# A change to a kernel

A Trainium2 kernel in raw Bass. Each change is traced through the code before it is run; then its result is given, and at the end why.

## The inputs

From the reference program:

~~~python
kernel_name = 'mk_recurrent_d2_jaxref_r8_5e4010'
~~~

The reference program's inputs, by name, type and shape:

~~~text
L0_attn_inputs: float32 [8, 1024, 128]
L0_attn_ln1_scale: float32 [128]
L0_attn_ln1_bias: float32 [128]
L0_attn_Wq: float32 [128, 16, 8]
L0_attn_bq: float32 [16, 8]
L0_attn_Wk: float32 [128, 16, 8]
L0_attn_bk: float32 [16, 8]
L0_attn_Wv: float32 [128, 16, 8]
L0_attn_bv: float32 [16, 8]
L0_attn_Wo: float32 [16, 8, 128]
L0_attn_bo: float32 [128]
L0_attn_ln2_scale: float32 [128]
L0_attn_ln2_bias: float32 [128]
L0_attn_W1: float32 [128, 512]
L0_attn_b1: float32 [512]
L0_attn_W2: float32 [512, 128]
L0_attn_b2: float32 [128]
L0_ffn_ln_gamma: float32 [128]
L0_ffn_ln_beta: float32 [128]
L0_ffn_abel_w: float32 [128, 128]
L0_ffn_abel_b: float32 [128]
L0_ffn_moe_gate_w: float32 [128, 8]
L0_ffn_moe_gate_b: float32 [8]
L0_ffn_ew1: float32 [8, 128, 256]
L0_ffn_eb1: float32 [8, 256]
L0_ffn_ew2: float32 [8, 256, 128]
L0_ffn_eb2: float32 [8, 128]
L0_ffn_gens: float32 [3, 128, 128]
L0_ffn_gc_w: float32 [256, 1]
L0_ffn_gc_b: float32 [1]
L1_attn_nu_log: float32 [32]
L1_attn_theta_log: float32 [32]
L1_attn_B_re: float32 [32, 128]
L1_attn_B_im: float32 [32, 128]
L1_attn_C_re: float32 [128, 32]
L1_attn_C_im: float32 [128, 32]
L1_attn_D_mat: float32 [128, 128]
L1_attn_W1: float32 [128, 512]
L1_attn_W2: float32 [512, 128]
L1_attn_res_logit: float32 []
L1_ffn_gate_w: float32 [128, 8]
L1_ffn_gate_b: float32 [8]
L1_ffn_rw1: float32 [8, 128, 256]
L1_ffn_rb1: float32 [8, 256]
L1_ffn_rw2: float32 [8, 128, 256]
L1_ffn_rb2: float32 [8, 256]
L1_ffn_rw3: float32 [8, 256, 128]
L1_ffn_rb3: float32 [8, 128]
L1_ffn_sw1: float32 [2, 128, 256]
L1_ffn_sb1: float32 [2, 256]
L1_ffn_sw2: float32 [2, 128, 256]
L1_ffn_sb2: float32 [2, 256]
L1_ffn_sw3: float32 [2, 256, 128]
L1_ffn_sb3: float32 [2, 128]
~~~

## The kernel

This version passes the check below. Parts that the changes do not touch are left out, as marked.

~~~python
from contextlib import ExitStack
import numpy as np
import concourse.bass as bass
from concourse import mybir
F32 = mybir.dt.float32
F32R = mybir.dt.float32r
I32 = mybir.dt.int32
ALU = mybir.AluOpType
ACT = mybir.ActivationFunctionType
AX = mybir.AxisListType
P = 128
B, S, D = 8, 1024, 128
T = S // P
C = 512
NC = S // C
TC = C // P
E = 8
NS = 2
HC = 2
MC = 4
KEPS = 0.001
# ... lines 22 to 32 left out
RING = 6
SPLIT_RING = 3
# ... lines 35 to 49 left out
STAGES = [_s for _j in sorted(HOOKS) for _s in HOOKS[_j]]
EARLY = [_s for _s in STAGES if _s.split(".")[0] in ("NL", "NZ", "ZA", "TA", "TF", "FS", "GA", "RX", "WT", "KV", "KVA", "Q")]
NEXT = [_s for _s in EARLY if _s.split(".")[0] not in ("NL", "NZ", "ZA", "FS", "RX")]
MISC = [_s for _s in STAGES if _s not in EARLY and _s.split(".")[0] not in
        ("LN2", "EV", "MIX", "SA", "PA", "LN3", "RY", "YS", "G1", "S1", "SB", "PB")]
# ... lines 55 to 71 left out
LAST = {kc: max(j for j in range(NH) if HIDDEN[j][:2] == kc) for kc in ACC}
FIRST = {kc: min(j for j in range(NH) if HIDDEN[j][:2] == kc) for kc in ACC}
VECS = {}
# ... lines 75 to 78 left out
    VECS[_name] = _n
    _n += _w
NVEC = _n
# ... lines 82 to 87 left out
DOWN = {"E0": 0, "E1": E * HC}
NDOWN = (2 * E + NS) * HC
MATS = ["wkv", "wkv_", "wq", "wo", "gca", "gcm", "bin", "cin", "dm"]
NMAT = len(MATS)
CONST = {"ident": (0, 128), "mask": (128, 128), "fold": (256, 128), "tie": (384, 64), "turn": (448, 1),
         "csign": (449, 1), "isign": (450, 1)}
NCONST = 451
def constants():
# ... lines 96 to 105 left out
    sel = np.zeros((2 * E, E, P), np.float32)
    for k in e:
        sel[k, k] = sel[k + E, k] = 1.0
    steps = np.broadcast_to(np.arange(S, dtype=np.float32), (P, S))
# ... lines 110 to 115 stand in the diff
    def __init__(self, sem, per, start=0):
        self.s, self.per, self.start = sem, per, start
    def at(self, i, k):
        i, ahead = i if isinstance(i, tuple) else (i, 0)
        return i * self.per + (self.start + ahead * self.per + k)
EXP_C = [1.9875691500E-4, 1.3981999507E-3, 8.3334519073E-3, 4.1665795894E-2, 1.6666665459E-1, 5.0000001201E-1]
def parts_of_inverse_two_pi(n):
    two_pi = 2 * 314159265358979323846264338327950288419716939937510582097494
    x = (10 ** 59 << 200) // two_pi
    out = []
    for _ in range(n):
        drop = x.bit_length() - 12
        part = (x >> drop) << drop
        out.append(float(part) * 2.0 ** -200)
        x -= part
    return out
def fused_kernel(nc, x, wpack, wdown, mats, vecs, rows, gates, ebias, gens, consts, sel, steps, out):
    with ExitStack() as ctx:
        def sb(name, shape, dt=F32):
            return ctx.enter_context(nc.sbuf_tensor(name, shape, dt))
        def sem(name, per=0, start=0):
            return Count(ctx.enter_context(nc.semaphore(name)), per, start)
        whi = sb("whi", [P, NW, P], F32R)
        wlo = sb("wlo", [P, NW, P], F32R)
        down = sb("down", [P, NDOWN, P])
        mat = sb("mat", [P, NMAT, P])
        vec = sb("vec", [P, NVEC])
# ... lines 143 to 145 left out
        con = sb("con", [P, NCONST])
        selr = sb("selr", [2 * E, E, P], F32R)
        rot = sb("rot", [P, P])
        table = sb("table", [P, S])
        x_tm = sb("x_tm", [P, T, D])
        zn = sb("zn", [P, T, D])
        za = sb("za", [P, T, D])
        zb = sb("zb", [P, T, D])
        aT = sb("aT", [P, NC, C])
        fhi = sb("fhi", [P, NC, C], F32R)
        flo = sb("flo", [P, NC, C], F32R)
        nT = sb("nT", [P, NC, C])
        kv = sb("kv", [P, T * 257])
        qT = sb("qT", [P, NC, C])
        sT = sb("sT", [P, NC, C])
        abT = sb("abT", [P, NC, C])
# ... lines 162 to 164 left out
        hid = sb("hid", [P, RING, C])
# ... lines 166 to 169 left out
        mv = sb("mv", [P, T, 2])
        va = sb("va", [P, 2, T])
        ra = sb("ra", [P, 2, T])
        rt = sb("rt", [P, 2, T])
        r1 = sb("r1", [P, 1, T])
        lg = sb("lg", [P, T, E])
        lw = sb("lw", [P, T, 2 * E])
        cmp1, cmp2 = (qT[:, 0, h * 256:(h + 1) * 256].rearrange("p (t e j) -> p t e j", e=E, j=E) for h in range(2))
        rank, wt = (qT[:, 1, h * 32:(h + 1) * 32].rearrange("p (t e) -> p t e", e=E) for h in range(2))
        top = qT[:, 1, 64:128].rearrange("p (t n) -> p t n", n=8)
        nmv = sb("nmv", [P, T, 2])
        nva, nra, nrt, nr1 = (sb(n, [P, w, T]) for n, w in (("nva", 2), ("nra", 2), ("nrt", 1), ("nr1", 1)))
        power = sb("power", [P, 1])
        pause = sb("pause", [P, 12])
        sm = sb("sm", [P, 4, T])
        one = sb("one", [P, 80])
        kvt = kv[:].rearrange("p (t n) -> p t n", n=257)
        tmp = [kv[:, q * C:(q + 1) * C] for q in range(4)]
        ident, mask, fold = con[:, 0:128], con[:, 128:256], con[:, 256:384]
        tie = con[:, 384:448].rearrange("p (a e j) -> p a e j", a=1, e=E)
        def flat(t):
            return t[:].rearrange("p a b -> p (a b)")
        def col(name, k=0):
            return vec[:, VECS[name] + k:VECS[name] + k + 1]
        ps = [ctx.enter_context(nc.psum_tensor(f"bank{n}", [P, C], F32)) for n in range(8)]
        acc_bank, wb_bank, up_bank, misc_bank, next_bank = ps[0], ps[1], ps[2:6], ps[6], ps[7]
        ld_down = sem("ld_down")
        ld_con = sem("ld_con")
        ld_w = [sem(f"ld_w{r}") for r in range(2)]
        w_hi, stage_used = sem("w_hi"), sem("stage_used")
# ... lines 200 to 206 stand in the diff
        up_read = [sem(f"up_read{b}", NUP // 4) for b in range(4)]
        misc_full, misc_read = sem("misc_full", len(MISC)), sem("misc_read", len(MISC), 1)
        next_full, next_read = sem("next_full", len(NEXT)), sem("next_read", len(NEXT))
        acc_read = sem("acc_read", len(ACC))
        wb_full = sem("wb_full", n_wb)
        hid_prod, hid_hi, hid_lo = sem("hid_prod", NPROD), sem("hid_hi", NSPLIT), sem("hid_lo", NSPLIT)
        hid_used = sem("hid_used", NH)
        vector_step, vector_early = sem("vector_step", N_VECTOR_STEPS), sem("vector_early", N_VECTOR_EARLY)
        pool_step, pool_early = sem("pool_step", N_POOL_STEPS), sem("pool_early", N_POOL_EARLY)
        next_moments, zn_ready, zb_ready, za_ready = (sem(n, 1) for n in ("next_moments", "zn_ready", "zb_ready", "za_ready"))
        f_hi, f_lo = sem("f_hi", NC), sem("f_lo", NC)
        phi_k = sem("phi_k", T // 2)
        margin_ready, margin_tanh = sem("margin_ready", 1), sem("margin_tanh", 1)
        ranked0, ranked1 = sem("ranked0", NC), sem("ranked1", NC)
        weights0_ready, weights1_ready = sem("weights0_ready", NC), sem("weights1_ready", NC)
        moments2, moments3 = sem("moments2", NC), sem("moments3", NC)
        y2_ready, y2_hi, y2_lo = sem("y2_ready", NC), sem("y2_hi", NC), sem("y2_lo", NC)
        ffn_ready, ffn_tanh, g0_ready = sem("ffn_ready", NC), sem("ffn_tanh", NC), sem("g0_ready", NC)
        p0_ready, z3_ready, n3_hi = sem("p0_ready", NC), sem("z3_ready", NC), sem("n3_hi", NC)
        logits_ready, exp_ready = sem("logits_ready", NC), sem("exp_ready", NC)
# ... lines 227 to 235 stand in the diff
            order, read = (NEXT, next_read) if name in NEXT else (MISC, misc_read)
            eng.wait_ge(read.s, read.at(i, order.index(name) + 1))
        def slice_complete(eng, i, j):
# ... lines 239 to 246 left out
        def acc_out(eng, i, kind, c):
            eng.wait_ge(acc_read.s, acc_read.at(i, ACC.index((kind, c)) + 1))
        def bank_of(eng, i, name):
            if name in NEXT:
                eng.wait_ge(next_full.s, next_full.at(i, NEXT.index(name) + 1))
                return next_bank, next_read.s
            eng.wait_ge(misc_full.s, misc_full.at(i, MISC.index(name) + 1))
            return misc_bank, misc_read.s
        def mlp_input(kind, c):
            return (ghi[:], glo[:]) if kind[0] == "M" else (fhi[:, c, :], flo[:, c, :])
# ... lines 257 to 264 stand in the diff
                n = min(8, NW - 8 * g)
                if g >= 2:
                    sp.wait_ge(stage_used.s, g - 1)
# ... lines 268 to 274 stand in the diff
                    read_out(sp, i, f"TQ.{c}")
                    sp.dma_start(ov[i][:, c * TC:(c + 1) * TC, :], x_tm[:, c * TC:(c + 1) * TC, :]).then_inc(stored.s, 16)
            with sp.Fori(0, B - 1) as i:
                sp.wait_ge(misc_full.s, misc_full.at(i, MISC.index("TX.1") + 1))
                sp.wait_ge(y2_ready.s, y2_ready.at(i, NC))
                sp.dma_start(zn[:], xv[i + 1]).then_inc(z_loaded.s, 16)
                store(i)
                sp.wait_ge(stored.s, stored.at(i, 16 * NC))
                sp.dma_start(x_tm[:], xv[i + 1]).then_inc(x_loaded.s, 16)
            store(B - 1)
            sp.wait_ge(stored.s, 16 * NC * B)
# ... lines 286 to 291 stand in the diff
            def step(ins):
# ... lines 293 to 298 stand in the diff
                step(g.tensor_tensor(c_(o), c_(a), c_(b), ALU.subtract))
            def mul(o, a, b):
                step(g.tensor_tensor(c_(o), c_(a), c_(b), ALU.mult))
            def lin(o, a, scale, shift=0.0):
                step(g.tensor_scalar(c_(o), c_(a), float(scale), float(shift), ALU.mult, ALU.add))
# ... lines 304 to 323 left out
            def constant(o, value):
                step(g.memset(c_(o), float(value)))
            def near(value):
                hi = float(np.float32(value))
                return hi, float(value) - hi
            def top12(value):
# ... lines 330 to 335 stand in the diff
            step(g.tensor_scalar(c_(12), c_(12), MAGIC, -MAGIC, ALU.add, ALU.add))
            lin(12, 12, -0.25)
            add(12, H, 12)
            p1, rest = top12(2 * np.pi)
            p2, p3 = top12(rest)
            lin(13, 12, p1)
# ... lines 342 to 350 left out
            ZH, ZL, ZA, ZB = 22, 23, 24, 25
# ... lines 352 to 417 left out
            MX, MN, Y, Q = 41, 42, 43, 44
# ... lines 419 to 451 left out
            mul(Q, Q, Q)
            lin(Q, Q, -1.0, 1.0)
            step(g.tensor_scalar(c_(Q), c_(Q), 0.0, None, ALU.max))
# ... lines 455 to 561 stand in the diff
                for s in STAGES:
                    if s not in EARLY:
                        stage_pool(s, i, do)
# ... lines 565 to 606 stand in the diff
                read = next_read if name in NEXT else misc_read
                if n or not isinstance(i, int) or i:
                    pe.wait_ge(read.s, read.at(i, n))
                return bank
            def filled(name, last):
                last.then_inc(next_full.s if name in NEXT else misc_full.s, 1)
            def transposes(name, i, src, c):
                bank = take(name, i)
                for t in range(TC):
                    last = tr(bank[:, t * P:(t + 1) * P], src[:, c * TC + t, :], ident)
                filled(name, last)
            def back(name, i, src, c):
                bank = take(name, i)
                for t in range(TC):
                    last = tr(bank[:, t * P:(t + 1) * P], src[:, c, t * P:(t + 1) * P], ident)
# ... lines 622 to 639 left out
            def early(s, n, i):
                base, c = s.split(".")[0], int(s[-1])
                if base == "TA":
                    pe.wait_ge(za_ready.s, za_ready.at(n, 1))
                    transposes(s, n, za, c)
                elif base == "TF":
                    pe.wait_ge(zb_ready.s, zb_ready.at(n, 1))
                    transposes(s, n, zb, c)
                elif base == "KV":
                    bank = take(s, n)
                    for h in range(2):
                        t = 2 * c + h
                        last = mm(bank[:, h * 256:(h + 1) * 256], nT[:, t // TC, (t % TC) * P:(t % TC + 1) * P],
                                  mat[:, 0:2, :].rearrange("p a b -> p (a b)"), start=True, stop=True)
                    filled(s, last)
                elif base == "GA":
                    logits(s, n, sT, range(T), 0)
                elif base == "WT":
                    pe.wait_ge(weights0_ready.s, weights0_ready.at(n, c + 1))
                    turn_weights(s, n, c)
                elif base == "KVA":
                    pe.wait_ge(phi_k.s, phi_k.at(n, T // 2))
                    bank = take(s, n)
                    for t in range(T):
                        last = mm(bank[:, 0:129], kvt[:, t, 0:P], kvt[:, t, P:257], start=(t == 0), stop=(t == T - 1))
                    filled(s, last)
                elif base == "Q":
                    filled(s, mm(take(s, n)[:], mat[:, 2, :], nT[:, c, :], start=True, stop=True))
# ... lines 668 to 748 left out
            def down_project(j, i):
# ... lines 750 to 756 left out
                if kind[0] == "M":
# ... lines 758 to 760 left out
                    ins = three(acc_bank[:], w, (hhi[:, m % SPLIT_RING, :], hlo[:, m % SPLIT_RING, :]), first, last)
                else:
                    slice_complete(pe, i, j)
                    ins = mm(acc_bank[:], down[:, DOWN[kind] + e * HC + k, :], hid[:, j % RING, :], start=first, stop=last)
                ins.then_inc(hid_used.s, 1)
            def batch(i, more):
                for j in range(NSLOT):
# ... lines 768 to 772 left out
                        broadcast(j, i)
                    for s in HOOKS.get(j, []):
                        if s not in EARLY:
# ... lines 776 to 783 stand in the diff
        @block.scalar
        def _(act):
            a_ = nc.scalar.activation
            for g in range(NSTAGE):
                n = min(8, NW - 8 * g)
# ... lines 789 to 797 stand in the diff
                    bank, read = bank_of(act, n, s)
                    a_(nT[:, c, :], bank[:], ACT.Identity, scale=col("ln1s"), bias=col("ln1b")).then_inc(read, 1)
                elif base == "TF":
                    if i is not None:
                        act.wait_ge(y_lo.s, y_lo.at(i, c + 1))
                    bank, read = bank_of(act, n, s)
                    a_(sT[:, c, :], bank[:], ACT.Identity, scale=col("gam"), bias=col("bet")).then_inc(read, 1)
                elif base == "FS":
                    read_out(act, n, f"TF.{c}")
                    if i is not None:
                        act.wait_ge(up_full.s, up_full.at(i, UP_OF[LAST["E1", c]] + 2))
                    a_(fhi[:, c, :], sT[:, c, :], ACT.Copy).then_inc(f_hi.s, 1)
                elif base == "GA":
                    act.wait_ge(margin_ready.s, margin_ready.at(n, 1))
                    a_(sm[:, 1, :], sm[:, 0, :], ACT.Tanh, scale=0.5).then_inc(margin_tanh.s, 1)
                elif base == "WT":
                    bank, read = bank_of(act, n, s)
                    a_(wT[:, c, :], bank[0:2 * E, :], ACT.Copy).then_inc(read, 1)
# ... lines 816 to 878 left out
            def high(j, i):
# ... lines 880 to 885 left out
                a_(hhi[:, m % SPLIT_RING, :], hid[:, j % RING, :], ACT.Copy).then_inc(hid_hi.s, 1)
            def batch(i, more):
                for j in range(NSLOT):
# ... lines 889 to 892 left out
                    for s in HOOKS.get(j, []):
                        if s not in EARLY:
                            stage_act(s, i)
                        elif more:
# ... lines 897 to 902 stand in the diff
        @block.vector
        def _(dve):
            v = nc.vector
            count = [0]
            def one_(n, w=1):
                return one[:, n:n + w]
            low_parts = [0]
            def low_part():
                g = low_parts[0]
                low_parts[0] += 1
                n = min(8, NW - 8 * g)
                dve.wait_ge(w_hi.s, g + 1)
                v.tensor_tensor(wlo[:, 8 * g:8 * g + n, :], stage[g % 2][:, 0:n, :],
                                whi[:, 8 * g:8 * g + n, :].bitcast(F32), ALU.subtract).then_inc(stage_used.s, 1)
            def pro(ins):
                count[0] += 1
                ins.then_inc(setup_step.s, 1)
                dve.wait_ge(setup_step.s, count[0])
                if count[0] % 8 == 0 and low_parts[0] < NSTAGE:
                    low_part()
            def rounded(dst, src):
                pro(v.tensor_scalar(dst, src, MAGIC, -MAGIC, ALU.add, ALU.add))
            nc_ = [0]
            def expm_step(ins):
                nc_[0] += 1
                ins.then_inc(expm_ready.s, 1)
# ... lines 929 to 962 stand in the diff
                rounded(f, t)
                pro(v.tensor_tensor(r, f, t, ALU.is_gt))
                pro(v.tensor_tensor(f, f, r, ALU.subtract))
                pro(v.tensor_scalar(r, f, 0.693359375, None, ALU.mult))
                pro(v.tensor_tensor(r, src, r, ALU.subtract))
                pro(v.tensor_scalar(z, f, -2.12194440e-4, None, ALU.mult))
                pro(v.tensor_tensor(r, r, z, ALU.subtract))
                pro(v.tensor_tensor(z, r, r, ALU.mult))
                pro(v.tensor_scalar(y, r, EXP_C[0], EXP_C[1], ALU.mult, ALU.add))
                for c in EXP_C[2:]:
                    pro(v.tensor_tensor(y, y, r, ALU.mult))
                    pro(v.tensor_scalar(y, y, c, None, ALU.add))
                pro(v.tensor_tensor(y, y, z, ALU.mult))
                pro(v.tensor_tensor(y, y, r, ALU.add))
                pro(v.tensor_scalar(y, y, 1.0, None, ALU.add))
# ... lines 978 to 1029 stand in the diff
                    done[0] += 1
                    ins.then_inc(sem_.s, 1)
                    dve.wait_ge(sem_.s, sem_.at(i, done[0]))
                return do, done
            def wide(t, n):
                return t.unsqueeze(len(t.shape)).to_broadcast([*t.shape, n])
            def ranks(do, c):
                q = lg[:, c * TC:(c + 1) * TC, :]
# ... lines 1038 to 1053 left out
            def early(s, n, i, do):
# ... lines 1055 to 1068 left out
                elif base == "GA":
# ... lines 1070 to 1074 left out
                    for t in range(T):
                        last = v.max(top[:, t, :], lg[:, t, :])
                    do(last)
                    v.tensor_tensor(sm[:, 0, :], top[:, :, 0], top[:, :, 1], ALU.subtract).then_inc(margin_ready.s, 1)
                elif base == "RX":
                    if c:
                        dve.wait_ge(weights0_ready.s, weights0_ready.at(n, c))
                    ranks(do, c)
                    v.tensor_scalar(wt, rank, 0.0, None, ALU.is_equal)
                    v.tensor_scalar(cmp1[:, 0, 0:TC, :], rank, 1.0, None, ALU.is_equal).then_inc(ranked0.s, 1)
                elif base == "KVA":
                    bank, read = bank_of(dve, n, s)
                    v.tensor_tensor(kvb[:, 0, :], bank[:, 0:P], mask, ALU.mult)
                    v.tensor_scalar(kvb[:, 1, :], mask, bank[:, P:P + 1], None, ALU.mult).then_inc(read, 1)
                elif base == "Q":
                    bank, read = bank_of(dve, n, s)
# ... lines 1091 to 1096 stand in the diff
                if base == "DEN":
                    bank, read = bank_of(dve, i, s)
                    v.reciprocal(tmp[c], bank[:]).then_inc(read, 1)
                elif base == "NUM":
                    bank, read = bank_of(dve, i, s)
                    read_out(dve, i, f"DEN.{c}")
                    v.tensor_tensor(qT[:, c, :], bank[:], tmp[c], ALU.mult).then_inc(read, 1)
# ... lines 1104 to 1206 left out
            def batch(i, more):
                do, done = steps_of(vector_step, i)
                do_early, done_early = steps_of(vector_early, (i, 1))
                for j in range(NSLOT):
# ... lines 1211 to 1214 left out
                    for s in HOOKS.get(j, []):
                        if s not in EARLY:
                            stage_dve(s, i, do)
# ... lines 1218 to 1226 stand in the diff
def kernel(**inputs):
    import numpy as _np
    import concourse.bacc as _bacc
# ... lines 1230 to 1237 left out
    def down(w):
# ... lines 1239 to 1266 left out
    gens = cat([_np.transpose(g, (1, 0, 2)), _np.transpose(g, (2, 0, 1))], axis=1)
    consts, sel, steps = constants()
# ... lines 1269 to 1272 left out
    args = [nc.dram_tensor(k, v.shape, F32, kind="ExternalInput").ap() for k, v in arrays.items()]
    args.append(nc.dram_tensor("y_out", (B, S, D), F32, kind="ExternalOutput").ap())
# ... lines 1275 to 1277 left out
~~~

## The check

Each version is built for the chip and then run in the instruction-level simulator with its race detector on. The run must end, and the outputs must be finite and agree with the reference within bounds. A version can fail by a data race, a semaphore race, a deadlock, NaN or inf, wrong values, a read of memory that it has not written, or a refusal by the build. The simulator fills memory that was never written with NaN and refuses most reads of bytes that still belong to an earlier tile. The race detector takes semaphore waits and drains, with what follows from them, as order. Queue order serves between TensorE's matmuls and transposes, except in the row-tile case below; on another engine it does not order a compute instruction's write after an earlier compute instruction's read, whatever the distance. It also counts as data races, when nothing orders them, two engines on one PSUM bank and 32-partition quadrant, reads included; two matmuls from different row tiles of one tiling mode into one bank and quadrant; and two Pool instructions in which different Q7 cores both read or both write the same 16 partitions, the cores being counted from each operand's start partition. A wait on an engine's compute instruction covers its earlier compute instructions. Most reads of SBUF or PSUM bytes last written under another tensor's name are refused, padding included.

## Change 1, to the kernel above

~~~diff
--- before.py
+++ after.py
@@ -110,6 +110,7 @@
     return c, sel.reshape(2 * E, E * P), np.ascontiguousarray(steps)
 EXPM_TERMS = 9
 EXPM_SQUARINGS = 4
+EXPM_STEPS = EXPM_TERMS + EXPM_SQUARINGS + 2
 N_VECTOR_STEPS, N_VECTOR_EARLY = 22, 11
 N_POOL_STEPS, N_POOL_EARLY = 20, 13
 class Count:
@@ -200,7 +201,7 @@
         setup_step, expm_ready, expm_product = sem("setup_step"), sem("expm_ready"), sem("expm_product")
         turns_ready, sines_ready = sem("turns_ready"), sem("sines_ready")
         turns_of_lambda, gamma_step, table_ready = sem("turns_of_lambda"), sem("gamma_step"), sem("table_ready")
-        setup_done = sem("setup_done")
+        setup_done, power_set = sem("setup_done"), sem("power_set")
         x_loaded, stored = sem("x_loaded", 16), sem("stored", 16 * NC)
         z_loaded = sem("z_loaded", 16)
         up_full = sem("up_full", NUP)
@@ -227,9 +228,11 @@
         v_ready = sem("v_ready", NC)
         y_hi, y_lo, g1_ready, p1_ready = sem("y_hi", NC), sem("y_lo", NC), sem("g1_ready", NC), sem("p1_ready", NC)
         NSTAGE = (NW + 7) // 8
-        stage = [kv[:, h * 1024:(h + 1) * 1024].rearrange("p (m n) -> p m n", n=P) for h in range(2)]
+        stage = [flat(hid)[:, h * 1024:(h + 1) * 1024].rearrange("p (m n) -> p m n", n=P) for h in range(2)]
+        sel_f = flat(hid)[0:2 * E, 2048:3072]
+        steps_, turns, turns_ = flat(x_tm), kv[:, 0:S], kv[:, S:2 * S]
         gen = flat(aT)[:, 0:6 * P].rearrange("p (k n) -> p k n", n=P)
-        xp = flat(nT).rearrange("p (k n) -> p k n", n=P)
+        xp = flat(abT).rearrange("p (k n) -> p k n", n=P)
         xv = x.rearrange("b (t p) d -> b p t d", p=P)
         ov = out.rearrange("b (t p) d -> b p t d", p=P)
         def read_out(eng, i, name):
@@ -257,8 +260,9 @@
         block = ctx.enter_context(nc.Block())
         @block.sync
         def _(sp):
+            sp.dma_start(zn[:], xv[0]).then_inc(z_loaded.s, 16)
             loads = ((con[:], consts), (vec[:], vecs), (row[:], rows), (gate[:], gates), (eb[:], ebias), (mat[:], mats),
-                     (gen, gens), (flat(zn), steps), (flat(zb)[0:2 * E], sel))
+                     (gen, gens), (steps_, steps), (sel_f, sel))
             for dst, src in loads:
                 sp.dma_start(dst, src).then_inc(ld_con.s, 16)
             for g in range(NSTAGE):
@@ -268,7 +272,6 @@
                 sp.dma_start(stage[g % 2][:, 0:n, :], wpack[:, 8 * g:8 * g + n, :]).then_inc(ld_w[g % 2].s, 16)
             sp.dma_start(down[:], wdown).then_inc(ld_down.s, 16)
             sp.wait_ge(setup_done.s, 2)
-            sp.dma_start(zn[:], xv[0]).then_inc(z_loaded.s, 16)
             sp.dma_start(x_tm[:], xv[0]).then_inc(x_loaded.s, 16)
             def store(i):
                 for c in range(NC):
@@ -286,6 +289,107 @@
         @block.gpsimd
         def _(pool):
             g = nc.gpsimd
+            g.memset(power[:], -0.5).then_inc(power_set.s, 1)
+            pool.wait_ge(power_set.s, 1)
+            def wide(t, n):
+                return t.unsqueeze(len(t.shape)).to_broadcast([*t.shape, n])
+            def rsqrt(o, a):
+                e = power[:]
+                for _ in range(len(a.shape) - 2):
+                    e = e.unsqueeze(1)
+                return g.tensor_tensor(o, a, e.to_broadcast(list(a.shape)), ALU.pow)
+            def steps_of(sem_, i):
+                done = [0]
+                def do(ins):
+                    done[0] += 1
+                    ins.then_inc(sem_.s, 1)
+                    pool.wait_ge(sem_.s, sem_.at(i, done[0]))
+                return do, done
+            holds = [0]
+            def hold():
+                k = 1 + holds[0] % 11
+                holds[0] += 1
+                g.tensor_tensor(pause[:, k:k + 1], power[:], power[:], ALU.add)
+            def scalars(*args):
+                hold()
+                return g.tensor_scalar(*args)
+            def scaled(dst, src, tiles, scale, sem_):
+                for t in tiles:
+                    last = g.tensor_scalar(dst[:, t, :], src[:, t, :], scale[:, t:t + 1], None, ALU.mult)
+                last.then_inc(sem_.s, 1)
+            def normalise(dst, src, tiles, m, r):
+                hold()
+                for t in tiles:
+                    last = g.tensor_scalar(dst[:, t, :], src[:, t, :], m[:, t, 0:1], r[:, 0, t:t + 1],
+                                           ALU.subtract, ALU.mult)
+                return last
+            def split_weights(do, c, sem_):
+                hi = lw[:, c * TC:(c + 1) * TC, 0:E]
+                do(scalars(hi.bitcast(F32R), wt, 1.0, 0.0, ALU.mult, ALU.add))
+                g.tensor_tensor(lw[:, c * TC:(c + 1) * TC, E:2 * E], wt, hi, ALU.subtract).then_inc(sem_.s, 1)
+            def early(s, n, i, do):
+                base = s.split(".")[0]
+                if base == "NZ":
+                    var = nmv[:, :, 1]
+                    pool.wait_ge(next_moments.s, next_moments.at(n, 1))
+                    do(scalars(nva[:, 0, :], var, 1.0, 1e-5, ALU.mult, ALU.add))
+                    do(rsqrt(nr1[:, 0, :], nva[:, 0, :]))
+                    normalise(zn, zn, range(T), nmv, nr1).then_inc(zn_ready.s, 1)
+                    do(g.tensor_tensor(nrt[:, 0, :], nr1[:, 0, :], nr1[:, 0, :], ALU.mult))
+                    do(g.tensor_tensor(nrt[:, 0, :], nrt[:, 0, :], var, ALU.mult))
+                    scalars(nva[:, 0, :], nrt[:, 0, :], 1.0, 1e-6, ALU.mult, ALU.add)
+                    do(g.tensor_scalar(nva[:, 1, :], nrt[:, 0, :], 1.0, 1e-5, ALU.mult, ALU.add))
+                    do(rsqrt(nra[:], nva[:]))
+                    if i is not None:
+                        pool.wait_ge(misc_full.s, misc_full.at(i, MISC.index("TY.1") + 1))
+                    hold()
+                    scaled(zb, zn, range(T), nra[:, 1, :], zb_ready)
+                elif base == "ZA":
+                    if i is not None:
+                        pool.wait_ge(misc_full.s, misc_full.at(i, MISC.index("T3.1") + 1))
+                        hold()
+                    scaled(za, zn, range(T), nra[:, 0, :], za_ready)
+                elif base == "KV":
+                    h = int(s[-1])
+                    read_out(pool, n, s)
+                    scalars(kvt[:, 2 * h:2 * h + 2, 0:P], kvt[:, 2 * h:2 * h + 2, 0:P], 0.0, KEPS, ALU.max,
+                                    ALU.add).then_inc(phi_k.s, 1)
+                elif base == "RX":
+                    c, q = int(s[-1]), cmp1[:, 0, 0:TC, :]
+                    if c == 0:
+                        pool.wait_ge(margin_tanh.s, margin_tanh.at(n, 1))
+                        scalars(sm[:, 2, :], sm[:, 1, :], 0.5, 0.5, ALU.mult, ALU.add)
+                        do(g.tensor_scalar(sm[:, 3, :], sm[:, 1, :], -0.5, 0.5, ALU.mult, ALU.add))
+                    pool.wait_ge(ranked0.s, ranked0.at(n, c + 1))
+                    g.tensor_tensor(wt, wt, wide(sm[:, 2, c * TC:(c + 1) * TC], E), ALU.mult)
+                    do(g.tensor_tensor(q, q, wide(sm[:, 3, c * TC:(c + 1) * TC], E), ALU.mult))
+                    do(g.tensor_tensor(wt, wt, q, ALU.add))
+                    split_weights(do, c, weights0_ready)
+            def stage_pool(s, i, do):
+                base, c = s.split(".")[0], int(s[-1])
+                tiles = range(c * TC, (c + 1) * TC)
+                if base in ("LN2", "LN3"):
+                    ready, eps, dst, src, sem_ = ((moments2, 1e-6, zb, zn, y2_ready) if base == "LN2" else
+                                                  (moments3, 1e-5, za, x_tm, z3_ready))
+                    t0 = c * TC
+                    pool.wait_ge(ready.s, ready.at(i, c + 1))
+                    do(scalars(va[:, 0, t0:t0 + TC], mv[:, t0:t0 + TC, 1], 1.0, eps, ALU.mult, ALU.add))
+                    do(rsqrt(r1[:, 0, t0:t0 + TC], va[:, 0, t0:t0 + TC]))
+                    normalise(dst, src, tiles, mv, r1).then_inc(sem_.s, 1)
+                elif base == "MIX":
+                    read_out(pool, i, f"GT.{c}")
+                    g.tensor_tensor(tmp[0], tmp[1], abT[:, c, :], ALU.subtract)
+                    do(scalars(tmp[2], tmp[2], 0.5, 0.5, ALU.mult, ALU.add))
+                    do(g.tensor_tensor(tmp[0], tmp[0], tmp[2], ALU.mult))
+                    do(g.tensor_tensor(tmp[0], tmp[0], abT[:, c, :], ALU.add))
+                    g.tensor_tensor(tmp[1], tmp[0], aT[:, c, :], ALU.add).then_inc(ffn_ready.s, 1)
+                    pool.wait_ge(ffn_tanh.s, ffn_tanh.at(i, c + 1))
+                    do(scalars(tmp[2], tmp[2], 1.0, 1.0, ALU.mult, ALU.add))
+                    g.tensor_tensor(abT[:, c, :], tmp[2], tmp[1], ALU.mult).then_inc(g0_ready.s, 1)
+                elif base == "RY":
+                    pool.wait_ge(ranked1.s, ranked1.at(i, c + 1))
+                    do(g.tensor_tensor(wt, rank, lg[:, c * TC:(c + 1) * TC, :], ALU.mult))
+                    split_weights(do, c, weights1_ready)
             count = [0]
             def c_(n):
                 return one[:, n:n + 1]
@@ -293,6 +397,9 @@
                 count[0] += 1
                 ins.then_inc(gamma_step.s, 1)
                 pool.wait_ge(gamma_step.s, count[0])
+                k, off = divmod(count[0] - GAMMA_FIRST, GAMMA_EVERY)
+                if off == 0 and 0 <= k < len(between):
+                    early(between[k], 0, None, do_first)
             def add(o, a, b):
                 step(g.tensor_tensor(c_(o), c_(a), c_(b), ALU.add))
             def sub(o, a, b):
@@ -330,6 +437,11 @@
                 t = np.float32(np.float32(value) * np.float32(4097.0))
                 hi = np.float32(t - np.float32(t - np.float32(value)))
                 return float(hi), float(value) - float(hi)
+            do_first, _ = steps_of(pool_early, 0)
+            POOL_EARLY = [s for s in EARLY if s.split(".")[0] in ("NZ", "ZA", "KV", "RX")]
+            for s in POOL_EARLY[:2]:
+                early(s, 0, None, do_first)
+            between, GAMMA_FIRST, GAMMA_EVERY = POOL_EARLY[2:], 60, 12
             pool.wait_ge(turns_of_lambda.s, 1)
             H, L = 7, 8
             lin(12, H, 4.0)
@@ -455,107 +567,6 @@
             constant(12, 0.5)
             step(g.tensor_tensor(c_(13), c_(Q), c_(12), ALU.pow))
             g.tensor_tensor(c_(13), c_(13), con[:, 450:451], ALU.mult).then_inc(table_ready.s, 1)
-            step(g.memset(power[:], -0.5))
-            pool.wait_ge(setup_done.s, 2)
-            def wide(t, n):
-                return t.unsqueeze(len(t.shape)).to_broadcast([*t.shape, n])
-            def rsqrt(o, a):
-                e = power[:]
-                for _ in range(len(a.shape) - 2):
-                    e = e.unsqueeze(1)
-                return g.tensor_tensor(o, a, e.to_broadcast(list(a.shape)), ALU.pow)
-            def steps_of(sem_, i):
-                done = [0]
-                def do(ins):
-                    done[0] += 1
-                    ins.then_inc(sem_.s, 1)
-                    pool.wait_ge(sem_.s, sem_.at(i, done[0]))
-                return do, done
-            holds = [0]
-            def hold():
-                k = 1 + holds[0] % 11
-                holds[0] += 1
-                g.tensor_tensor(pause[:, k:k + 1], power[:], power[:], ALU.add)
-            def scalars(*args):
-                hold()
-                return g.tensor_scalar(*args)
-            def scaled(dst, src, tiles, scale, sem_):
-                for t in tiles:
-                    last = g.tensor_scalar(dst[:, t, :], src[:, t, :], scale[:, t:t + 1], None, ALU.mult)
-                last.then_inc(sem_.s, 1)
-            def normalise(dst, src, tiles, m, r):
-                hold()
-                for t in tiles:
-                    last = g.tensor_scalar(dst[:, t, :], src[:, t, :], m[:, t, 0:1], r[:, 0, t:t + 1],
-                                           ALU.subtract, ALU.mult)
-                return last
-            def split_weights(do, c, sem_):
-                hi = lw[:, c * TC:(c + 1) * TC, 0:E]
-                do(scalars(hi.bitcast(F32R), wt, 1.0, 0.0, ALU.mult, ALU.add))
-                g.tensor_tensor(lw[:, c * TC:(c + 1) * TC, E:2 * E], wt, hi, ALU.subtract).then_inc(sem_.s, 1)
-            def early(s, n, i, do):
-                base = s.split(".")[0]
-                if base == "NZ":
-                    var = nmv[:, :, 1]
-                    pool.wait_ge(next_moments.s, next_moments.at(n, 1))
-                    do(scalars(nva[:, 0, :], var, 1.0, 1e-5, ALU.mult, ALU.add))
-                    do(rsqrt(nr1[:, 0, :], nva[:, 0, :]))
-                    normalise(zn, zn, range(T), nmv, nr1).then_inc(zn_ready.s, 1)
-                    do(g.tensor_tensor(nrt[:, 0, :], nr1[:, 0, :], nr1[:, 0, :], ALU.mult))
-                    do(g.tensor_tensor(nrt[:, 0, :], nrt[:, 0, :], var, ALU.mult))
-                    scalars(nva[:, 0, :], nrt[:, 0, :], 1.0, 1e-6, ALU.mult, ALU.add)
-                    do(g.tensor_scalar(nva[:, 1, :], nrt[:, 0, :], 1.0, 1e-5, ALU.mult, ALU.add))
-                    do(rsqrt(nra[:], nva[:]))
-                    if i is not None:
-                        pool.wait_ge(misc_full.s, misc_full.at(i, MISC.index("TY.1") + 1))
-                    hold()
-                    scaled(zb, zn, range(T), nra[:, 1, :], zb_ready)
-                elif base == "ZA":
-                    if i is not None:
-                        pool.wait_ge(misc_full.s, misc_full.at(i, MISC.index("T3.1") + 1))
-                        hold()
-                    scaled(za, zn, range(T), nra[:, 0, :], za_ready)
-                elif base == "KV":
-                    h = int(s[-1])
-                    read_out(pool, n, s)
-                    scalars(kvt[:, 2 * h:2 * h + 2, 0:P], kvt[:, 2 * h:2 * h + 2, 0:P], 0.0, KEPS, ALU.max,
-                                    ALU.add).then_inc(phi_k.s, 1)
-                elif base == "RX":
-                    c, q = int(s[-1]), cmp1[:, 0, 0:TC, :]
-                    if c == 0:
-                        pool.wait_ge(margin_tanh.s, margin_tanh.at(n, 1))
-                        scalars(sm[:, 2, :], sm[:, 1, :], 0.5, 0.5, ALU.mult, ALU.add)
-                        do(g.tensor_scalar(sm[:, 3, :], sm[:, 1, :], -0.5, 0.5, ALU.mult, ALU.add))
-                    pool.wait_ge(ranked0.s, ranked0.at(n, c + 1))
-                    g.tensor_tensor(wt, wt, wide(sm[:, 2, c * TC:(c + 1) * TC], E), ALU.mult)
-                    do(g.tensor_tensor(q, q, wide(sm[:, 3, c * TC:(c + 1) * TC], E), ALU.mult))
-                    do(g.tensor_tensor(wt, wt, q, ALU.add))
-                    split_weights(do, c, weights0_ready)
-            def stage_pool(s, i, do):
-                base, c = s.split(".")[0], int(s[-1])
-                tiles = range(c * TC, (c + 1) * TC)
-                if base in ("LN2", "LN3"):
-                    ready, eps, dst, src, sem_ = ((moments2, 1e-6, zb, zn, y2_ready) if base == "LN2" else
-                                                  (moments3, 1e-5, za, x_tm, z3_ready))
-                    t0 = c * TC
-                    pool.wait_ge(ready.s, ready.at(i, c + 1))
-                    do(scalars(va[:, 0, t0:t0 + TC], mv[:, t0:t0 + TC, 1], 1.0, eps, ALU.mult, ALU.add))
-                    do(rsqrt(r1[:, 0, t0:t0 + TC], va[:, 0, t0:t0 + TC]))
-                    normalise(dst, src, tiles, mv, r1).then_inc(sem_.s, 1)
-                elif base == "MIX":
-                    read_out(pool, i, f"GT.{c}")
-                    g.tensor_tensor(tmp[0], tmp[1], abT[:, c, :], ALU.subtract)
-                    do(scalars(tmp[2], tmp[2], 0.5, 0.5, ALU.mult, ALU.add))
-                    do(g.tensor_tensor(tmp[0], tmp[0], tmp[2], ALU.mult))
-                    do(g.tensor_tensor(tmp[0], tmp[0], abT[:, c, :], ALU.add))
-                    g.tensor_tensor(tmp[1], tmp[0], aT[:, c, :], ALU.add).then_inc(ffn_ready.s, 1)
-                    pool.wait_ge(ffn_tanh.s, ffn_tanh.at(i, c + 1))
-                    do(scalars(tmp[2], tmp[2], 1.0, 1.0, ALU.mult, ALU.add))
-                    g.tensor_tensor(abT[:, c, :], tmp[2], tmp[1], ALU.mult).then_inc(g0_ready.s, 1)
-                elif base == "RY":
-                    pool.wait_ge(ranked1.s, ranked1.at(i, c + 1))
-                    do(g.tensor_tensor(wt, rank, lg[:, c * TC:(c + 1) * TC, :], ALU.mult))
-                    split_weights(do, c, weights1_ready)
             def batch(i, more):
                 do, done = steps_of(pool_step, i)
                 do_early, done_early = steps_of(pool_early, (i, 1))
@@ -565,42 +576,30 @@
                     elif more:
                         early(s, (i, 1), i, do_early)
                 assert done[0] == N_POOL_STEPS and done_early[0] in (0, N_POOL_EARLY), ("pool", done, done_early)
-            do, _ = steps_of(pool_early, 0)
-            for s in EARLY:
-                early(s, 0, None, do)
+            pool.wait_ge(setup_done.s, 2)
             with pool.Fori(0, B - 1) as i:
                 batch(i, True)
             batch(B - 1, False)
         @block.tensor
         def _(pe):
             mm, tr = nc.tensor.matmul, nc.tensor.transpose
-            pe.wait_ge(ld_con.s, 16 * 9)
-            n = 0
-            for step in range(EXPM_TERMS - 1):
-                n += 1
-                pe.wait_ge(expm_ready.s, n)
-                for m in range(3):
-                    last = mm(ps[0][:, m * P:(m + 1) * P], gen[:, 3 + m, :], xp[:, m, :], start=True, stop=True)
+            def expm_products(n):
+                pe.wait_ge(expm_ready.s, n + 1)
+                if n < EXPM_TERMS - 1:
+                    for m in range(3):
+                        last = mm(ps[0][:, m * P:(m + 1) * P], gen[:, 3 + m, :], xp[:, m, :], start=True, stop=True)
+                elif n == EXPM_TERMS - 1:
+                    for m in range(3):
+                        last = tr(ps[1][:, m * P:(m + 1) * P], xp[:, m, :], ident)
+                elif n < EXPM_TERMS + EXPM_SQUARINGS:
+                    for m in range(3):
+                        mm(ps[0][:, m * P:(m + 1) * P], xp[:, 3 + m, :], xp[:, m, :], start=True, stop=True)
+                        last = mm(ps[1][:, m * P:(m + 1) * P], xp[:, m, :], xp[:, 3 + m, :], start=True, stop=True)
+                elif n == EXPM_TERMS + EXPM_SQUARINGS:
+                    last = mm(ps[0][:, 0:P], xp[:, 1, :], xp[:, 3, :], start=True, stop=True)
+                else:
+                    last = mm(ps[0][:, 0:P], xp[:, 6, :], xp[:, 2, :], start=True, stop=True)
                 last.then_inc(expm_product.s, 1)
-            n += 1
-            pe.wait_ge(expm_ready.s, n)
-            for m in range(3):
-                last = tr(ps[1][:, m * P:(m + 1) * P], xp[:, m, :], ident)
-            last.then_inc(expm_product.s, 1)
-            for step in range(EXPM_SQUARINGS):
-                n += 1
-                pe.wait_ge(expm_ready.s, n)
-                for m in range(3):
-                    mm(ps[0][:, m * P:(m + 1) * P], xp[:, 3 + m, :], xp[:, m, :], start=True, stop=True)
-                    last = mm(ps[1][:, m * P:(m + 1) * P], xp[:, m, :], xp[:, 3 + m, :], start=True, stop=True)
-                last.then_inc(expm_product.s, 1)
-            n += 1
-            pe.wait_ge(expm_ready.s, n)
-            mm(ps[0][:, 0:P], xp[:, 1, :], xp[:, 3, :], start=True, stop=True).then_inc(expm_product.s, 1)
-            n += 1
-            pe.wait_ge(expm_ready.s, n)
-            mm(ps[0][:, 0:P], xp[:, 6, :], xp[:, 2, :], start=True, stop=True).then_inc(expm_product.s, 1)
-            pe.wait_ge(setup_done.s, 2)
             def take(name, i):
                 order, bank = (NEXT, next_bank) if name in NEXT else (MISC, misc_bank)
                 n = order.index(name)
@@ -776,8 +775,12 @@
                             stage_pe(s, i)
                         elif more:
                             early(s, (i, 1), i)
-            for s in EARLY:
+            pe.wait_ge(ld_con.s, 16 * 9)
+            for n, s in enumerate(EARLY):
+                if n < EXPM_STEPS:
+                    expm_products(n)
                 early(s, 0, None)
+            pe.wait_ge(setup_done.s, 2)
             with pe.Fori(0, B - 1) as i:
                 batch(i, True)
             batch(B - 1, False)
@@ -789,9 +792,8 @@
                 act.wait_ge(ld_w[g % 2].s, 16 * (g // 2 + 1))
                 a_(whi[:, 8 * g:8 * g + n, :], stage[g % 2][:, 0:n, :], ACT.Copy).then_inc(w_hi.s, 1)
             act.wait_ge(turns_ready.s, 1)
-            a_(table[:], flat(za), ACT.Sin, scale=6.2831845).then_inc(sines_ready.s, 1)
+            a_(table[:], turns, ACT.Sin, scale=6.2831845).then_inc(sines_ready.s, 1)
             a_(one[:, 70:71], col("res"), ACT.Tanh, scale=0.5).then_inc(sines_ready.s, 1)
-            act.wait_ge(setup_done.s, 2)
             def early(s, n, i):
                 base, c = s.split(".")[0], int(s[-1])
                 if base == "TA":
@@ -897,6 +899,7 @@
                             early(s, (i, 1), i)
             for s in EARLY:
                 early(s, 0, None)
+            act.wait_ge(setup_done.s, 2)
             with act.Fori(0, B - 1) as i:
                 batch(i, True)
             batch(B - 1, False)
@@ -929,34 +932,23 @@
                 dve.wait_ge(expm_ready.s, nc_[0])
             def eye(k):
                 return ident.rearrange("p (a n) -> p a n", a=1).to_broadcast([P, k, P])
-            dve.wait_ge(ld_con.s, 16 * 9)
-            pro(v.tensor_scalar(gen, gen, 0.5 ** EXPM_SQUARINGS, None, ALU.mult))
             x3 = xp[:, 0:3, :]
             p0 = ps[0][:, 0:3 * P].rearrange("p (k n) -> p k n", n=P)
             p1 = ps[1][:, 0:3 * P].rearrange("p (k n) -> p k n", n=P)
-            expm_step(v.scalar_tensor_tensor(out=x3, in0=gen[:, 0:3, :], scalar=1.0 / EXPM_TERMS, in1=eye(3),
-                                             op0=ALU.mult, op1=ALU.add))
-            n = 0
-            for term in range(EXPM_TERMS - 1, 0, -1):
-                n += 1
-                dve.wait_ge(expm_product.s, n)
-                expm_step(v.scalar_tensor_tensor(out=x3, in0=p0, scalar=1.0 / term, in1=eye(3), op0=ALU.mult,
-                                                 op1=ALU.add))
-            n += 1
-            dve.wait_ge(expm_product.s, n)
-            expm_step(v.tensor_copy(xp[:, 3:6, :], p1))
-            for q in range(EXPM_SQUARINGS):
-                n += 1
-                dve.wait_ge(expm_product.s, n)
-                v.tensor_copy(x3, p0)
-                expm_step(v.tensor_copy(xp[:, 3:6, :], p1))
-            n += 1
-            dve.wait_ge(expm_product.s, n)
-            expm_step(v.tensor_copy(xp[:, 6, :], ps[0][:, 0:P]))
-            n += 1
-            dve.wait_ge(expm_product.s, n)
-            pro(v.tensor_copy(rot[:], ps[0][:, 0:P]))
-            pro(v.tensor_copy(selr[:].rearrange("k e n -> k (e n)"), flat(zb)[0:2 * E, :]))
+            def expm_part(n):
+                dve.wait_ge(expm_product.s, n + 1)
+                if n < EXPM_TERMS - 1:
+                    expm_step(v.scalar_tensor_tensor(out=x3, in0=p0, scalar=1.0 / (EXPM_TERMS - 1 - n), in1=eye(3),
+                                                     op0=ALU.mult, op1=ALU.add))
+                elif n == EXPM_TERMS - 1:
+                    expm_step(v.tensor_copy(xp[:, 3:6, :], p1))
+                elif n < EXPM_TERMS + EXPM_SQUARINGS:
+                    v.tensor_copy(x3, p0)
+                    expm_step(v.tensor_copy(xp[:, 3:6, :], p1))
+                elif n == EXPM_TERMS + EXPM_SQUARINGS:
+                    expm_step(v.tensor_copy(xp[:, 6, :], ps[0][:, 0:P]))
+                else:
+                    pro(v.tensor_copy(rot[:], ps[0][:, 0:P]))
             def exponential(dst, src, w, base):
                 t, f, r, z, y = (one_(base + 2 * q, w) for q in range(5))
                 pro(v.tensor_scalar(t, src, 1.44269504088896341, 0.5, ALU.mult, ALU.add))
@@ -978,52 +970,6 @@
                 pro(v.tensor_scalar(f, f, -126.0, None, ALU.max))
                 pro(v.tensor_scalar(t.bitcast(I32), f, 127.0, 8388608.0, ALU.add, ALU.mult))
                 pro(v.tensor_tensor(dst, y, t, ALU.mult))
-            exponential(one_(0, 2), vec[:, VECS["nu"]:VECS["nu"] + 2], 2, 10)
-            pro(v.tensor_scalar(one_(2), one_(0), -1.0, None, ALU.mult))
-            exponential(one_(3), one_(2), 1, 10)
-            th, tl, c0 = one_(4), one_(5), one_(6)
-            pro(v.tensor_scalar(c0, one_(1), 4097.0, None, ALU.mult))
-            pro(v.tensor_tensor(tl, c0, one_(1), ALU.subtract))
-            pro(v.tensor_tensor(th, c0, tl, ALU.subtract))
-            pro(v.tensor_tensor(tl, one_(1), th, ALU.subtract))
-            NP_ = 6
-            for q, part in enumerate(parts_of_inverse_two_pi(NP_)):
-                pro(v.tensor_scalar(one_(20 + q), th, part, None, ALU.mult))
-                pro(v.tensor_scalar(one_(20 + NP_ + q), tl, part, None, ALU.mult))
-            q_, n_, h_ = one_(20, 2 * NP_), one_(34, 2 * NP_), one_(46, 2 * NP_)
-            rounded(n_, q_)
-            pro(v.tensor_tensor(q_, q_, n_, ALU.subtract))
-            pro(v.tensor_scalar(h_, q_, 1.5 * 2.0 ** 11, -1.5 * 2.0 ** 11, ALU.add, ALU.add))
-            pro(v.tensor_tensor(q_, q_, h_, ALU.subtract))
-            pro(v.tensor_reduce(one_(7), h_, AX.X, ALU.add))
-            pro(v.tensor_reduce(one_(8), q_, AX.X, ALU.add))
-            rounded(one_(9), one_(7))
-            pro(v.tensor_tensor(one_(7), one_(7), one_(9), ALU.subtract))
-            dve.sem_inc(turns_of_lambda.s, 1)
-            A_, B_, steps_ = flat(za), flat(zb), flat(zn)
-            pro(v.tensor_scalar(A_, steps_, one_(7), None, ALU.mult))
-            rounded(B_, A_)
-            pro(v.tensor_tensor(A_, A_, B_, ALU.subtract))
-            pro(v.tensor_scalar(B_, steps_, one_(8), con[:, 448:449], ALU.mult, ALU.add))
-            pro(v.tensor_tensor(A_, A_, B_, ALU.add))
-            rounded(B_, A_)
-            count_turns = v.tensor_tensor(A_, A_, B_, ALU.subtract)
-            count_turns.then_inc(turns_ready.s, 1)
-            while low_parts[0] < NSTAGE:
-                low_part()
-            dve.wait_ge(sines_ready.s, 2)
-            pro(v.tensor_scalar(mat[:, 7, :], mat[:, 7, :], con[:, 449:450], None, ALU.mult))
-            pro(v.tensor_scalar(one_(71), one_(70), 0.5, 0.5, ALU.mult, ALU.add))
-            pro(v.tensor_scalar(one_(72), col("gcb"), 0.5, None, ALU.mult))
-            pro(v.tensor_tensor(one_(73), col("sb3", 0), col("sb3", 1), ALU.add))
-            pro(v.tensor_scalar(one_(74), one_(73), 0.5, None, ALU.mult))
-            pro(v.tensor_scalar(one_(75), col("bq"), KEPS, None, ALU.add))
-            dve.wait_ge(ld_down.s, 16)
-            shared = down[:, DOWN["E1"] + E * HC:NDOWN, :]
-            pro(v.tensor_scalar(shared, shared, 1.0 / NS, None, ALU.mult))
-            dve.wait_ge(stage_used.s, NSTAGE)
-            dve.sem_inc(misc_read.s, 1)
-            dve.sem_inc(setup_done.s, 2)
             def steps_of(sem_, i):
                 done = [0]
                 def do(ins):
@@ -1091,6 +1037,65 @@
                     if c == 0:
                         dve.wait_ge(weights0_ready.s, weights0_ready.at(n, NC))
                     v.tensor_scalar(qT[:, c, :], bank[:], one_(75), KEPS, ALU.add, ALU.max).then_inc(read, 1)
+            do_first, _ = steps_of(vector_early, 0)
+            for s in EARLY[:2]:
+                early(s, 0, None, do_first)
+            dve.wait_ge(ld_con.s, 16 * 9)
+            pro(v.tensor_scalar(gen, gen, 0.5 ** EXPM_SQUARINGS, None, ALU.mult))
+            pro(v.tensor_scalar(one_(72), col("gcb"), 0.5, None, ALU.mult))
+            pro(v.tensor_tensor(one_(73), col("sb3", 0), col("sb3", 1), ALU.add))
+            pro(v.tensor_scalar(one_(74), one_(73), 0.5, None, ALU.mult))
+            pro(v.tensor_scalar(one_(75), col("bq"), KEPS, None, ALU.add))
+            pro(v.tensor_copy(selr[:].rearrange("k e n -> k (e n)"), sel_f))
+            exponential(one_(0, 2), vec[:, VECS["nu"]:VECS["nu"] + 2], 2, 10)
+            pro(v.tensor_scalar(one_(2), one_(0), -1.0, None, ALU.mult))
+            exponential(one_(3), one_(2), 1, 10)
+            th, tl, c0 = one_(4), one_(5), one_(6)
+            pro(v.tensor_scalar(c0, one_(1), 4097.0, None, ALU.mult))
+            pro(v.tensor_tensor(tl, c0, one_(1), ALU.subtract))
+            pro(v.tensor_tensor(th, c0, tl, ALU.subtract))
+            pro(v.tensor_tensor(tl, one_(1), th, ALU.subtract))
+            NP_ = 6
+            for q, part in enumerate(parts_of_inverse_two_pi(NP_)):
+                pro(v.tensor_scalar(one_(20 + q), th, part, None, ALU.mult))
+                pro(v.tensor_scalar(one_(20 + NP_ + q), tl, part, None, ALU.mult))
+            q_, n_, h_ = one_(20, 2 * NP_), one_(34, 2 * NP_), one_(46, 2 * NP_)
+            rounded(n_, q_)
+            pro(v.tensor_tensor(q_, q_, n_, ALU.subtract))
+            pro(v.tensor_scalar(h_, q_, 1.5 * 2.0 ** 11, -1.5 * 2.0 ** 11, ALU.add, ALU.add))
+            pro(v.tensor_tensor(q_, q_, h_, ALU.subtract))
+            pro(v.tensor_reduce(one_(7), h_, AX.X, ALU.add))
+            pro(v.tensor_reduce(one_(8), q_, AX.X, ALU.add))
+            rounded(one_(9), one_(7))
+            pro(v.tensor_tensor(one_(7), one_(7), one_(9), ALU.subtract))
+            dve.sem_inc(turns_of_lambda.s, 1)
+            A_, B_ = turns, turns_
+            pro(v.tensor_scalar(A_, steps_, one_(7), None, ALU.mult))
+            rounded(B_, A_)
+            pro(v.tensor_tensor(A_, A_, B_, ALU.subtract))
+            pro(v.tensor_scalar(B_, steps_, one_(8), con[:, 448:449], ALU.mult, ALU.add))
+            pro(v.tensor_tensor(A_, A_, B_, ALU.add))
+            rounded(B_, A_)
+            count_turns = v.tensor_tensor(A_, A_, B_, ALU.subtract)
+            count_turns.then_inc(turns_ready.s, 1)
+            while low_parts[0] < NSTAGE:
+                low_part()
+            dve.wait_ge(sines_ready.s, 2)
+            expm_step(v.scalar_tensor_tensor(out=x3, in0=gen[:, 0:3, :], scalar=1.0 / EXPM_TERMS, in1=eye(3),
+                                             op0=ALU.mult, op1=ALU.add))
+            for n, s in enumerate(EARLY):
+                if n < EXPM_STEPS:
+                    expm_part(n)
+                if n >= 2:
+                    early(s, 0, None, do_first)
+            pro(v.tensor_scalar(mat[:, 7, :], mat[:, 7, :], con[:, 449:450], None, ALU.mult))
+            pro(v.tensor_scalar(one_(71), one_(70), 0.5, 0.5, ALU.mult, ALU.add))
+            dve.wait_ge(ld_down.s, 16)
+            shared = down[:, DOWN["E1"] + E * HC:NDOWN, :]
+            pro(v.tensor_scalar(shared, shared, 1.0 / NS, None, ALU.mult))
+            dve.wait_ge(stage_used.s, NSTAGE)
+            dve.sem_inc(misc_read.s, 1)
+            dve.sem_inc(setup_done.s, 2)
             def stage_dve(s, i, do):
                 base, c = s.split(".")[0], int(s[-1])
                 tiles = range(c * TC, (c + 1) * TC)
@@ -1218,9 +1223,6 @@
                         elif more:
                             early(s, (i, 1), i, do_early)
                 assert done[0] == N_VECTOR_STEPS and done_early[0] in (0, N_VECTOR_EARLY), ("dve", done, done_early)
-            do, _ = steps_of(vector_early, 0)
-            for s in EARLY:
-                early(s, 0, None, do)
             with dve.Fori(0, B - 1) as i:
                 batch(i, True)
             batch(B - 1, False)
~~~

### Trace

1. Hunks in order.
- Constants: `EXPM_STEPS` = 9+4+2 = 15. One new semaphore, `power_set`.
- Views: `stage` moves from kv to hid 0:2048, `sel_f` from zb to hid 2048:3072 (partitions 0:16), `steps_` from zn to x_tm, turns from za/zb to kv 0:1024 and 1024:2048, `xp` from nT to abT. `gen` stays in aT.
- sync: the first zn load goes first; the x_tm load stays behind setup_done.
- gpsimd: power and the helpers move up. NZ and ZA run before the gamma chain, and KV/RX run inside `step`. setup_done is waited before the batches.
- tensor: the matrix exponential becomes `expm_products(n)`, interleaved with EARLY.
- scalar: setup_done moves behind the early stages.
- vector: `EARLY[:2]` run first, then constants, turns and sines, then `expm_part(n)` with the other early stages, then the final scalings and setup_done.

2. View sizes. hid is 6*512 = 3072 columns. Stage halves take 0:1024 and 1024:2048, and sel takes 2048:3072 = 8*128. x_tm flat is 1024 = S. kv has 8*257 = 2056 columns, and turns use 2048. abT flat is 1024, eight blocks, of which xp uses 0..6. All fit, and each read is under the name that was written.

3. Do the nine loads still match `16 * 9`? con, vec, row, gate, eb, mat, gen, steps and sel make nine. zn counts on z_loaded alone. Vector and tensor wait for the full 144. Scalar reads vec only after `turns_ready`, which vector raises after its own ld_con wait. Pool's first stages (NZ, ZA) take only zn, nmv and power as inputs from outside, and its gamma chain waits turns_of_lambda, raised after that ld_con wait.

4. Exponential counts. The initial `expm_step` makes expm_ready 1. Tensor n=0 waits 1, multiplies, and sets expm_product to 1. `expm_part(0)` waits 1, uses 1/(9-1-0) = 1/8, and sets ready to 2. n=7 uses 1/1. n=8 waits ready 9 and transposes; the part copies xp 3:6. n=9..12 are four squarings. n=13 copies xp 6. n=14 waits ready 15 = 1 + parts 0..13, and its part writes rot. This equals the old sequence. PSUM banks are ps[0] and ps[1], while early stages use only NEXT's bank ps[7], so no bank is shared. Each overwrite of xp or ps follows a wait from the other side.

5. Does EARLY hold 15 entries? HOOKS is left out. Names used by the code suggest NZ, ZA, two each of NL, TA, TF, FS, RX, WT, Q, four KV (`phi_k` counts T // 2 = 4), GA and KVA: about 22. That exceeds 15, so rot is reached.

6. Could the interleaving block? Tensor at n: product n, then stage n. Vector at n: wait for product n, then stage n. Tensor's product n needs ready n+1, given by vector's part n-1, which comes before vector's stage n-1 and needs only product n-1. Vector's part n needs tensor past stage n-1. That stage may need vector stages up to n-1, all issued by then. TA/TF need za/zb from pool, which come before pool's first gamma wait. NZ needs next_moments from vector's `EARLY[:2]`, or at worst later, and the turns do not wait for pool. Every edge points backward.

7. Pool inside `step`: `between` is KV.0..3 and RX.0..1 in EARLY order, at counts 60, 72, 84, 96, 108, 120. KV.0 waits next_read, which needs vector past `sines_ready`. Sines need turns, the w_hi chain and scalar, none of which waits for pool in the printed lines. Is count 120 reached? Most of the gamma chain (in lines 342 to 451) is left out; about a hundred lines of compensated arithmetic plausibly exceed it, but this is not shown. `do` calls: NZ 6, RX.0 4, RX.1 3, total 13 = `N_POOL_EARLY`. WT waits weights0_ready from RX.c, and RX.1 on vector waits RX.0 on pool; both sit earlier in the order.

8. Does an inserted stage disturb a gamma step? `step` has already waited for its instruction, and the stage touches kv, sm, wt, cmp1, lw, power and pause, never `one`. `do_first`, `between` and the GAMMA constants are bound before the first `lin`. power is written and waited on `power_set` before use. The holds keep their former order.

9. kv: turns against the KV stage. Vector writes A_ and B_, then `count_turns` raises turns_ready. Scalar waits it, Sin reads turns, and sines_ready rises. Vector waits 2 before the first expm_step. If vector fills kv, `sines_ready` orders it behind both Sin and count_turns. If scalar fills it, its own earlier read needs real order, since queue order does not serve: Sin → sines_ready → expm_ready → tensor → next_full → scalar. That chain exists because tensor runs `expm_products(0)` before any stage. Pool writes kv only after `read_out`. The writer of column 256 (the ones) is left out. The tmp views overwrite seven of the eight ones columns each batch, so it must be renewed per batch, presumably at KV and after the turns.

10. Other reused bytes. The early writes that are printed go to zn, zb, za, nT, sT, fhi, sm, wT, kvb, qT; none lies in hid, x_tm, abT or aT. hid: vector waits `stage_used` NSTAGE before setup_done, and sel was copied by `pro`. x_tm: the steps reads were waited by `pro`, or by turns_ready through sines_ready for everything earlier, before sync's load. abT/aT: vector's part 14 waits product 15, which covers tensor's reads. Every other engine waits setup_done, which vector raises, before its first batch.

11. Values read early. Q needs `one_(75)`, set by a waited `pro` beforehand. KV and Q use mat 0:3; the later scaling writes mat 7. `one_(71)`, `one_(72)` and `one_(74)` have no reader in the printed early stages. The selr copy is waited. Pool's columns stay below 70 in printed code, and vector's setup writes to `one` after turns_of_lambda go only to 71, so no overlap.

12. Semaphores: `sem_inc(misc_read)` comes late, but printed early stages touch misc only when `i is not None`, and tensor's batch waits setup_done after it. next_read increments stay serial through `take`. x_loaded is not needed by any printed early stage.

13. Operands: Pool touches SBUF only. Vector's tensor_copy and scalar_tensor_tensor keep one PSUM input, and all SBUF inputs start at partition 0.

14. Weighing: no printed line yields a fault. The riskiest new access is the KV stage writing kv over the turns, closed by `dve.wait_ge(sines_ready.s, 2)` before the first `expm_step`, with tensor held behind it by `pe.wait_ge(expm_ready.s, n + 1)`. Residual risk lies in left-out lines: the gamma step count (a hang) and the ones column (wrong values). The forecast is a pass.

Verdict before the run: it passes the check (chance of passing: 87 in 100).

### Result

The version passed the check.

## Why change 1 passed

A near version read memory that it had not written, or went out of bounds:

~~~text
RuntimeError: Attempt to read data for sbuf tensor one (id: 53) accessed memory that's uninitialized
~~~

From that version to this one:

~~~diff
--- before.py
+++ after.py
@@ -1043,4 +1043,8 @@
             dve.wait_ge(ld_con.s, 16 * 9)
             pro(v.tensor_scalar(gen, gen, 0.5 ** EXPM_SQUARINGS, None, ALU.mult))
+            pro(v.tensor_scalar(one_(72), col("gcb"), 0.5, None, ALU.mult))
+            pro(v.tensor_tensor(one_(73), col("sb3", 0), col("sb3", 1), ALU.add))
+            pro(v.tensor_scalar(one_(74), one_(73), 0.5, None, ALU.mult))
+            pro(v.tensor_scalar(one_(75), col("bq"), KEPS, None, ALU.add))
             pro(v.tensor_copy(selr[:].rearrange("k e n -> k (e n)"), sel_f))
             exponential(one_(0, 2), vec[:, VECS["nu"]:VECS["nu"] + 2], 2, 10)
@@ -1087,8 +1091,4 @@
             pro(v.tensor_scalar(mat[:, 7, :], mat[:, 7, :], con[:, 449:450], None, ALU.mult))
             pro(v.tensor_scalar(one_(71), one_(70), 0.5, 0.5, ALU.mult, ALU.add))
-            pro(v.tensor_scalar(one_(72), col("gcb"), 0.5, None, ALU.mult))
-            pro(v.tensor_tensor(one_(73), col("sb3", 0), col("sb3", 1), ALU.add))
-            pro(v.tensor_scalar(one_(74), one_(73), 0.5, None, ALU.mult))
-            pro(v.tensor_scalar(one_(75), col("bq"), KEPS, None, ALU.add))
             dve.wait_ge(ld_down.s, 16)
             shared = down[:, DOWN["E1"] + E * HC:NDOWN, :]
~~~

The early stages now run before vector raises `setup_done`, so every constant they read must be written before them. The tightest case is vector's Q stage, `v.tensor_scalar(qT[:, c, :], bank[:], one_(75), KEPS, ALU.add, ALU.max)`. Before the change, the whole setup preceded every early stage, which protected this read.

Here `pro(v.tensor_scalar(one_(75), col("bq"), KEPS, None, ALU.add))` stands after `dve.wait_ge(ld_con.s, 16 * 9)` and far ahead of the `for n, s in enumerate(EARLY)` loop. `pro` also waits for `setup_step`, so the value has landed and is not merely issued.

The near version differs only in where the writes of `one_(72)` to `one_(75)` stand: after that loop. Its message names sbuf tensor `one` as uninitialized. The reader is likely this Q stage, since it is the only printed early stage that reads one of those four columns; the message itself does not name the instruction. The deciding rule, that most reads of never-written memory are refused, comes from the stated check and the message. `one_(71)` stays behind the loop in both versions, and this version passes.

On a chip. No chip run of this version is shown, and a pass in the simulator leaves that open.

The trace in hindsight. Step 11 decided it: "Q needs `one_(75)`, set by a waited `pro` beforehand". Step 14 ranked the kv reuse as the riskiest access instead; the near version shows that the placement of `one_(75)` was at least as easy to break.

Recounted: 15 exponential steps, 13 pool `do` calls (6 + 4 + 3), nine loads for 144, seven ones columns below 2048. Step 10's list of early writes omits `lw`, the kv views and the small moment tiles; none of them shares bytes with hid, x_tm, abT or aT.

Steps 5, 7 and 9 leaned on left-out lines. The pass settles that the gamma chain reaches its last inserted stage and that the ones column is right when it is read.

To carry over. When first-batch stages are moved ahead of the end-of-setup wait, list every constant column those stages read and find its completed write before the first stage that reads it, on whichever engine writes it.
